# A change to a kernel

A Trainium2 kernel in raw Bass. Each change is traced through the code before it is run; then its result is given, and at the end why.

## The inputs

The reference program's inputs, by name, type and shape:

~~~text
x: float32 [1, 128, 512]
ctx_2048: float32 [1, 12544, 512]
L0_xattn_q_w: float32 [512, 512]
L0_xattn_q_b: float32 [512]
L0_xattn_k_w: float32 [512, 512]
L0_xattn_k_b: float32 [512]
L0_xattn_v_w: float32 [512, 512]
L0_xattn_v_b: float32 [512]
L0_xattn_k_img_w: float32 [512, 512]
L0_xattn_k_img_b: float32 [512]
L0_xattn_v_img_w: float32 [512, 512]
L0_xattn_v_img_b: float32 [512]
L0_xattn_o_w: float32 [512, 512]
L0_xattn_o_b: float32 [512]
L0_xattn_norm_q_w: float32 [512]
L0_xattn_norm_k_w: float32 [512]
L0_xattn_norm_k_img_w: float32 [512]
L0_attn_wq_codes: float32 [512, 2048]
L0_attn_wq_scales: float32 [16, 2048]
L0_attn_bq: float32 [2048]
L0_attn_wk_codes: float32 [512, 2048]
L0_attn_wk_scales: float32 [16, 2048]
L0_attn_bk: float32 [2048]
L0_attn_wv_codes: float32 [512, 2048]
L0_attn_wv_scales: float32 [16, 2048]
L0_attn_bv: float32 [2048]
L0_attn_wo_codes: float32 [2048, 512]
L0_attn_wo_scales: float32 [64, 512]
L0_attn_bo: float32 [512]
L0_ffn_gate_w: float32 [32, 512]
L0_ffn_gate_bias: float32 [32]
L0_ffn_w1: float32 [32, 512, 256]
L0_ffn_w2: float32 [32, 256, 512]
L0_ffn_w3: float32 [32, 512, 256]
L0_ffn_shared_gate: float32 [512, 512]
L0_ffn_shared_up: float32 [512, 512]
L0_ffn_shared_down: float32 [512, 512]
~~~

## The kernel

This version passes the check below. Parts that the changes do not touch are left out, as marked.

~~~python
import concourse.bass as bass
from concourse import mybir
from contextlib import ExitStack
F32 = mybir.dt.float32
F32R = mybir.dt.float32r
ALU = mybir.AluOpType
ACT = mybir.ActivationFunctionType
AX = mybir.AxisListType
P = 128
D = 512
DC = D // P
NH, HD = 16, 32
HC = P // HD
NK = 12544
IMG = 257
GK = 512
GT = GK // P
IT = 3
CD = DC // 2
NPOS = 7
TXT0 = IMG - 1
NG = 1 + (NK - TXT0) // GK
assert TXT0 + (NG - 1) * GK == NK and (IT - 1) * P < IMG <= IT * P
SH, SD = 16, 128
# ... lines 25 to 38 left out
def program(nc, t, out):
    ctx = ExitStack()
    with ctx:
# ... lines 42 to 46 left out
        def semaphore(name):
            return ctx.enter_context(nc.semaphore(name))
# ... lines 49 to 59 left out
        NST = 3
        stk = sb("k_stack", 64 * KB, [P, NH, GK], F32R)
        q_st = [sb(f"q_stack{i}", (96 + 8 * i) * KB, [P, NH, P], F32R) for i in range(2)]
# ... lines 63 to 82 left out
        PT_AT = (184, 186, 188, 174, 198, 200, 202, 204)
        NPT = len(PT_AT)
        pt_sb = [sb(f"pt{i}", at * KB, [P, GK]) for i, at in enumerate(PT_AT)]
        k_bias = [sb(f"k_bias{i}", at * KB, [P, D]) for i, at in enumerate((200, 190))]
        ot_sb = sb("ot_sb", 102 * KB, [P, D])
# ... lines 88 to 91 left out
        ident = sb("ident", 206 * KB, [P, P])
        small = sb("small", 206 * KB + 512, [P, 256])
        cols = iter(range(0, 256, 16))
        nm = [small[:, c:c + NH] for c in (next(cols), next(cols))]
        nm_init, ngm, dm, al = (small[:, c:c + NH] for c in (next(cols), next(cols), next(cols), next(cols)))
        ls = [small[:, c:c + NH] for c in (next(cols), next(cols))]
# ... lines 98 to 103 left out
        rl = small[:, 192:192 + NH]
# ... lines 105 to 109 left out
        TA = 3 * P
# ... lines 111 to 134 left out
        ynt_hi, ynt_lo = (sb(f"ynt_{n}", at * KB, [P, D], F32R) for n, at in (("hi", 200), ("lo", 202)))
# ... lines 136 to 150 left out
        x3t_hi, x3t_lo = (sb(f"x3t_{n}", at * KB, [P, D], F32R) for n, at in (("hi", 192), ("lo", 194)))
# ... lines 152 to 158 left out
        score, sc, gw = (rt[:, i, :] for i in range(3))
# ... lines 160 to 165 left out
        ps = [ctx.enter_context(nc.psum_tensor(f"ps{i}", [P, 512], F32)) for i in range(8)]
        ps_a, ps_t, ps_pt, ps_o = ps[0:2], ps[2], (ps[3], ps[7]), ps[4]
        ps_s = ps[5:7]
        NS = len(ps_s)
        ps_q = (*ps_pt, *ps_s)
# ... lines 171 to 178 left out
        e_dve = semaphore("dve_chain")
        e_lnx, e_lnxt, e_lnxc = semaphore("x_normed"), semaphore("x_normed_t"), semaphore("x_normed_t_stored")
        e_qp, e_qb, e_qsq = semaphore("q_projected"), semaphore("q_biased"), semaphore("q_squared")
        e_q3 = semaphore("q_repeated")
# ... lines 183 to 188 stand in the diff
        e_tt = semaphore("weight_sums")
        e_sum, e_ahi, e_ab = semaphore("key_sums"), semaphore("block_hi"), semaphore("block_split")
        e_pp, e_kpre = semaphore("product_done"), semaphore("first_product_biased")
        e_u2, e_p5 = semaphore("sum_copied"), semaphore("fifth_product_copied")
        e_chi, e_clo = semaphore("cx_hi"), semaphore("cx_lo")
        e_kp, e_vp = semaphore("k_projected"), semaphore("v_projected")
        e_kb, e_sq, e_r, e_kn = semaphore("k_biased"), semaphore("k_squared"), semaphore("k_rms"), semaphore("k_normed")
        e_kt, e_khi, e_klo, e_v = semaphore("k_transposed"), semaphore("kt_hi"), semaphore("kt_lo"), semaphore("v_stored")
        e_stk = [[semaphore(f"keys_stacked{i}_{j}") for j in range(HC)] for i in range(2)]
        e_qk = semaphore("scores")
        e_gm, e_nm, e_exp = semaphore("group_max"), semaphore("running_max"), semaphore("exp")
        e_pta = semaphore("pt_stored_by_scalar")
        e_pt, e_pte, e_pv = semaphore("p_transposed"), semaphore("pt_stored"), semaphore("pv_batch")
        e_dm, e_al, e_l1, e_l2 = semaphore("max_step"), semaphore("alpha"), semaphore("l_scaled"), semaphore("l_added")
        e_osc, e_oc, e_ot, e_oadd = semaphore("o_scaled"), semaphore("ot_stored"), semaphore("o_transposed"), semaphore("o_added")
# ... lines 204 to 219 left out
        e_ss, e_smax, e_sexp, e_sn = semaphore("self_scores"), semaphore("self_max"), semaphore("self_exp"), semaphore("self_normed")
# ... lines 221 to 246 left out
            return (loop or 1 <= s < NG), (loop or s + 1 < NG), (loop or 1 <= s <= NG), (loop or s >= 2)
        NPROD = NPOS * 3 * CD
        SLOTS = NH // 2
# ... lines 250 to 256 stand in the diff
        def score_bank(s, h):
            return (*ps_s, *ps_a)[h % 4] if draining(s, h) else ps_s[h % NS]
# ... lines 259 to 265 stand in the diff
            if not loop and s == 1:
                return 0, IMG
            if not loop and s == 2:
# ... lines 269 to 278 left out
        def _(eng):
            def load_weight(i):
                eng.dma_start(stage[i][:, :, :], wview(t[W_NAMES[i] + "_wt"])).then_inc(e_w[i], 16)
            def load(g, p):
                at = p * CD * P
                first = TXT0 + (g - 1) * GK + at if isinstance(g, int) else bass.ds(g * GK + (TXT0 - GK + at), CD * P)
                keys = slice(first, first + CD * P) if isinstance(g, int) else first
                eng.dma_start(cx[:, :, at:at + CD * P], cxt[:, :, keys]).then_inc(e_c[p], 16)
            def stack(p, image):
                keys = slice(0, IMG + 1 if image else GK)
                for j in range(HC):
                    for r, part in enumerate((kt_hi, kt_lo, kt_hi)):
                        eng.dma_start(stk[r * HD:(r + 1) * HD, p * NH // 2 + j:(p + 1) * NH // 2:HC, keys].bitcast(F32),
                                      part[j * HD:(j + 1) * HD, CD * p:CD * (p + 1), keys].bitcast(F32)).then_inc(e_stk[p][j], 16)
# ... lines 293 to 321 left out
            def step(eng, s, m, loop=False):
                cur, nxt, score, _ = parts(s, loop)
                if score:
# ... lines 325 to 327 left out
                    else:
                        eng.wait_ge(e_qk, (s - 1) * NH)
# ... lines 330 to 341 left out
                if 1 <= s < NG:
                    load_next(s)
                    eng.wait_ge(e_klo, s * GT + GT)
                    if score:
                        eng.wait_ge(e_qk, s * NH - NH // 2)
# ... lines 347 to 368 left out
            eng.wait_ge(e_pv, (NG - 1) * (NH // HC))
            load_matrix("k")
            eng.wait_ge(e_qk, NG * NH)
            load_matrix("v")
            eng.wait_ge(e_pv, NG * (NH // HC))
# ... lines 374 to 397 left out
        def _(eng):
            sel = row_ones[:, :, :]
            eng.memset(sel, 0.0).then_inc(e_pool, 1)
            eng.memset(ident[:, :], 0.0).then_inc(e_pool, 1)
# ... lines 402 to 477 left out
            def step(eng, s, m, loop=False):
                cur, nxt, _, _ = parts(s, loop)
# ... lines 480 to 503 left out
                def split_first(p):
                    free(p, 1)
                    tile1 = cx[:, :, 2 * p * P:(2 * p + 1) * P].rearrange("p (i c) k -> p i c k", i=2)
                    hi, lo = (blk[:, 0:2, part, :].rearrange("p i (c k) -> p i c k", c=CD) for part in range(2))
# ... lines 508 to 569 left out
                if s in (NG - 1, NG):
                    eng.wait_ge(e_al, s - 1)
                    eng.wait_ge(e_oadd, s - 2)
                    o3 = o_st[1][:, :].rearrange("p (h d) -> p h d", h=NH)
                    eng.tensor_tensor(o3, o3, al.unsqueeze(2).broadcast_to((P, NH, HD)), ALU.mult).then_inc(e_osc, 1)
# ... lines 575 to 591 left out
            eng.tensor_scalar(rstd_neg, rstd, -1.0, None, ALU.mult).then_inc(e_rs, 1)
        @block.scalar
        def _(eng):
            copy, exp, square = ACT.Copy, ACT.Exp, ACT.Square
# ... lines 596 to 632 left out
            def stack_queries(i, lo, hi):
                for c in range(lo, hi):
                    eng.wait_ge(e_qt, i * DC + c + 1)
                    eng.activation(q_st[i][0:NST * HD, c * HC:(c + 1) * HC, :],
                                   ps_q[c][0:NST * HD, :].rearrange("p (j q) -> p j q", j=HC), copy).then_inc(e_qst, 1)
            def square_keys(g, j, n):
                eng.wait_ge(e_kb, g * GT + j + 1)
                if g or j:
                    eng.wait_ge(e_sq, g * GT + j)
                eng.activation(squares[:, :], kb[KB_OF[j]][:, :], square, scale=D ** -0.5,
                               accum_out=k_ss[:, j:j + 1]).then_inc(e_sq, n)
            def scale_keys(g, j, n):
                eng.wait_ge(e_r, g * GT + j + 1)
                eng.activation(kb[KB_OF[j]][:, :], kb[KB_OF[j]][:, :], copy, scale=k_r[:, j:j + 1]).then_inc(e_kn, n)
            def keys_high(g, j, n):
                eng.wait_ge(e_kt, g * GT + j + 1)
                eng.activation(kt_hi[:, :, j * P:(j + 1) * P],
                               ps_t[:, :].rearrange("p (c k) -> p c k", c=DC), copy).then_inc(e_khi, n)
            def image():
# ... lines 652 to 660 left out
                eng.activation(q_sq[:, :], qf[:, :], square, scale=D ** -0.5, accum_out=q_ss).then_inc(e_qsq, 1)
# ... lines 662 to 664 left out
                scale_keys(0, *IMAGE_TILES[0])
                split_weight(2)
                square_keys(0, *IMAGE_TILES[1])
                keys_high(0, *IMAGE_TILES[0])
                square_keys(0, *IMAGE_TILES[2])
                scale_keys(0, *IMAGE_TILES[1])
                scale_keys(0, *IMAGE_TILES[2])
                keys_high(0, *IMAGE_TILES[1])
# ... lines 673 to 675 left out
                eng.activation(q_thrice[1][:, :, :].rearrange("p h (r d) -> p h r d", r=NST),
                               qf[:, :].rearrange("p (h d) -> p h d", h=NH).unsqueeze(2).broadcast_to((P, NH, NST, HD)),
                               copy).then_inc(e_q3, 1)
                keys_high(0, *IMAGE_TILES[2])
# ... lines 680 to 690 left out
            def step(eng, s, m, loop=False):
                cur, nxt, score, end = parts(s, loop)
                g = s - 1
                par = m % 2
                lo, hi = mask(s, loop)
                if not loop and s == 0:
                    image()
                    plain_values(0)
                    square_keys(1, 0, 1)
                    plain_values(1)
                    scale_keys(1, 0, 1)
                    split_weight(8)
# ... lines 703 to 710 stand in the diff
                            eng.wait_ge(e_pv, gp * (NH // HC) + (hp - NPT) // HC + 1)
                        n = P * (IT if gp == 0 else GT)
                        eng.activation(pt_sb[hp % NPT][:, 0:n], ps_pt[hp % 2][:, 0:n], copy).then_inc(e_pta, 1)
                def store_product(p, i):
                    dst, done = ((u2_sb, e_u2), (p5_sb, e_p5))[i - 2]
                    eng.wait_ge(e_pp, s * (2 * NPOS) + (NPOS * p + i + 1))
                    if loop or s > 0:
# ... lines 718 to 731 stand in the diff
                def store_attention():
                    eng.wait_ge(e_pv, (s - 2) * (NH // HC) + NH // HC - (1 if s > NG else 0))
                    if s > 2:
                        eng.wait_ge(e_ot, s - 2)
                    if s <= NG:
                        eng.activation(ot_sb[:, :], ps_o[:, :], copy).then_inc(e_oc, 1)
                    else:
                        eng.activation(ot_sb[:, 0:TA], ps_o[:, 0:TA], copy).then_inc(e_oc, 1)
                        eng.wait_ge(e_pv, NG * (NH // HC))
                        eng.activation(ot_sb[:, TA:], ps_s[0][:, 0:P], copy).then_inc(e_oc, 1)
                def slot(j):
                    p, kk = j // (SLOTS // 2) - 1, j % (SLOTS // 2)
                    more = nxt if p == 0 else cur
                    if more and kk == 2:
                        store_product(p, 2)
                    if cur and j == 1:
                        square_keys(s, SQUARE_AT[j], 1)
# ... lines 749 to 755 stand in the diff
                        square_keys(s, SQUARE_AT[j], 1)
                    if cur and j in KT_AT:
                        if j == KT_AT[0]:
                            stacked_last()
                        keys_high(s, KT_AT.index(j), 1)
                    if score:
                        exponential(2 * j)
                    if more and kk == 2:
                        store_product(p, 3)
                    if score:
                        exponential(2 * j + 1)
                    if cur and j in SCALE_AT:
# ... lines 768 to 799 stand in the diff
                if i % NB == 0:
                    eng.wait_ge(e_wl[QKV[i // NB]], 16)
                if i == NWH - 1:
                    eng.wait_ge(e_ap, 1)
                elif i >= NWH:
# ... lines 805 to 808 left out
            eng.activation(xnt[:, 0:TA], ps_t[:, 0:TA], copy).then_inc(e_atc, 1)
            eng.wait_ge(e_at, 2)
            eng.activation(xnt[:, TA:], ps_s[0][:, 0:P], copy).then_inc(e_atc, 1)
# ... lines 812 to 814 left out
            eng.activation(ynt_hi[:, :], ps_t[:, :], copy).then_inc(e_lntc, 1)
# ... lines 816 to 828 left out
            for b in range(NB):
                eng.wait_ge(e_smax, b + 1)
                for i in range(HB):
                    h = b * HB + i
                    eng.activation(sp[:, h * P:(h + 1) * P], ps_sc[b][:, i * P:(i + 1) * P], exp,
                                               bias=s_nb[:, h:h + 1], scale=SD ** -0.5, accum_out=s_sum[:, h:h + 1]).then_inc(e_sexp, 1)
# ... lines 835 to 854 left out
            eng.activation(x3t[:, :], ps_t[:, :], copy).then_inc(e_lntc, 1)
            eng.activation(x3t_hi[:, :], ps_t[:, :], copy).then_inc(e_x3hi, 1)
            eng.wait_ge(e_lg, 1)
            eng.wait_ge(e_rs, 5)
            eng.activation(score, ps_lg[:, 0:NE], exp, scale=rstd_neg).then_inc(e_lge, 1)
# ... lines 860 to 870 left out
        def _(eng):
            n_dve = [0]
            def chain(ins):
                n_dve[0] += 1
                ins.then_inc(e_dve, 1)
                eng.wait_ge(e_dve, n_dve[0])
            n_centered = iter((2, 3))
            def center(dst, src):
# ... lines 879 to 881 left out
                eng.tensor_scalar(dst, src, mv[:, 0:1], None, ALU.subtract).then_inc(e_ln, 1)
            def split_weight(i):
# ... lines 884 to 891 left out
                eng.tensor_tensor(dst, whole, high.bitcast(F32), ALU.subtract).then_inc(e_wlo, 1)
# ... lines 893 to 897 left out
            eng.tensor_tensor(row_lo[:, :], row_sb[:, :], row_hi[:, :].bitcast(F32), ALU.subtract).then_inc(e_rowo, 1)
            eng.wait_ge(e_rs, 1)
            eng.tensor_scalar(ln_x[:, :], x_sb[:, :], mv[:, 0:1], rstd, ALU.subtract, ALU.mult).then_inc(e_lnx, 1)
# ... lines 901 to 903 left out
            def queries_low(i, lo, hi):
                low = slice((NST - 1) * HD, NST * HD)
                for c in range(lo, hi):
                    heads = q_st[i][low, c * HC:(c + 1) * HC, :]
                    eng.wait_ge(e_qst, i * DC + c + 1)
                    eng.tensor_tensor(heads, ps_q[c][low, :].rearrange("p (j q) -> p j q", j=HC), heads.bitcast(F32),
                                      ALU.subtract).then_inc(e_qlo, 1)
            def keys_low(g, j, n):
                part = slice(j * P, (j + 1) * P)
                eng.wait_ge(e_khi, g * GT + j + 1)
                eng.tensor_tensor(kt_lo[:, :, part], ps_t[:, :].rearrange("p (c k) -> p c k", c=DC),
                                  kt_hi[:, :, part].bitcast(F32), ALU.subtract).then_inc(e_klo, n)
            def image():
# ... lines 917 to 921 left out
                eng.tensor_tensor(qf[:, :], ps_s[0][:, :], q_rows[:, 0, :], ALU.add).then_inc(e_qb, 1)
# ... lines 923 to 929 left out
                eng.tensor_tensor(q_thrice[0][:, :, :].rearrange("p h (r d) -> p h r d", r=NST), by_stack(qn[:, :]),
                                  by_stack(q_rows[:, 2, :]), ALU.mult).then_inc(e_qh, 1)
# ... lines 932 to 936 left out
                eng.tensor_tensor(qf[:, :], qn[:, :], q_rows[:, 3, :], ALU.mult).then_inc(e_qh, 1)
# ... lines 938 to 954 left out
            def step(eng, s, m, loop=False):
                cur, nxt, score, end = parts(s, loop)
                g = s - 1
                par = m % 2
                lo, hi = mask(s, loop)
# ... lines 960 to 982 left out
                def values(p, k):
                    v = v_second[par][k] if p < 0 else v_first[(m + 1) % 3][k]
                    done(s, p, 4 if k else 5)
                    if k:
                        eng.wait_ge(e_p5, s * 2 + p)
                        if loop or s >= 2:
                            eng.wait_ge(e_pv, (s - 1) * (NH // HC))
# ... lines 990 to 997 stand in the diff
                            eng.wait_ge(e_pv, gp * (NH // HC) + (hp - NPT) // HC + 1)
                        n = P * (IT if gp == 0 else GT)
                        eng.tensor_copy(pt_sb[hp % NPT][:, 0:n], ps_pt[hp % 2][:, 0:n]).then_inc(e_pte, 1)
                def maximum(h):
                    old = nm_init if (not loop and s in (1, 2)) else nm[par]
                    eng.wait_ge(e_qk, g * NH + h + 1)
                    eng.tensor_reduce(ngm[:, h:h + 1], score_bank(s, h)[:, lo:hi], AX.X, ALU.max, negate=True).then_inc(e_gm, 1)
                    eng.wait_ge(e_gm, g * NH + h + 1)
                    eng.tensor_tensor(nm[1 - par][:, h:h + 1], ngm[:, h:h + 1], old[:, h:h + 1], ALU.min).then_inc(e_nm, 1)
                    if h == NH - 1:
                        eng.wait_ge(e_nm, g * NH + NH)
# ... lines 1009 to 1014 stand in the diff
                        eng.wait_ge(e_l2, (s - 2))
                        eng.wait_ge(e_oadd, (s - 2))
# ... lines 1017 to 1022 stand in the diff
                    if not loop and s == NG + 1:
                        eng.wait_ge(e_img, 3)
# ... lines 1025 to 1030 stand in the diff
                        eng.tensor_tensor(o3, o3, al.unsqueeze(2).broadcast_to((P, NH, HD)), ALU.mult).then_inc(e_osc, 1)
                def add_attention():
                    eng.wait_ge(e_ot, (s - 2) + 1)
                    eng.wait_ge(e_osc, (s - 2) + 1)
                    if not loop and s == NG + 1:
                        for i, (src, part) in enumerate(((ps_t[:, 0:TA], slice(0, TA)), (ps_s[1][:, 0:P], slice(TA, D)))):
                            n = (part.stop - part.start) // HD
                            heads = rl[:, part.start // HD:part.stop // HD].unsqueeze(2).broadcast_to((P, n, HD))
                            dst = o_st[0][:, part]
                            eng.wait_ge(e_ot, NG + i)
                            chain(eng.tensor_tensor(dst.rearrange("p (h d) -> p h d", h=n), src.rearrange("p (h d) -> p h d", h=n),
                                                    heads, ALU.mult))
                            eng.tensor_tensor(dst, dst, o_st[1][:, part], ALU.add).then_inc(e_osum, 1)
                    else:
                        eng.tensor_tensor(o_st[st][:, :], ps_t[:, :], o_st[st][:, :], ALU.add).then_inc(e_oadd, 1)
                def slot(j):
                    p, kk = j // (SLOTS // 2) - 1, j % (SLOTS // 2)
                    more = nxt if p == 0 else cur
                    if cur and j == 0 and s > 1:
                        second_key_tile(s - 1, 0)
                    if cur and j == 4:
                        second_key_tile(s, -1)
                    if s == 1 and j == 1:
                        eng.wait_ge(e_wlo, 9)
                    if more and kk == 1:
                        first_key_tile(p)
                    if more and kk == 3:
# ... lines 1058 to 1070 stand in the diff
                        first_key_tile_started(p)
                    if more and kk == 3:
# ... lines 1073 to 1106 stand in the diff
                eng.tensor_tensor(self_block(weight_lo, i), self_block(weight, i), weight_hi[i % NWH][:, :, :].bitcast(F32),
                                  ALU.subtract).then_inc(e_slo, 1)
            self_low(0)
            self_low(1)
# ... lines 1111 to 1115 left out
            def add_bias(n, b):
                part = qkv[n][:, b * 512:(b + 1) * 512]
                eng.wait_ge(e_bias[n], 16)
                eng.wait_ge(e_pj, NB * QKV.index(n) + b + 1)
                eng.wait_ge(e_rs, 3)
                eng.scalar_tensor_tensor(part, ps_pj[b % 2][:, :], rstd, part, ALU.mult, ALU.add).then_inc(e_pjb, 1)
            eng.wait_ge(e_lntc, 1)
            eng.tensor_tensor(ynt_lo[:, :], ps_t[:, :], ynt_hi[:, :].bitcast(F32), ALU.subtract).then_inc(e_ylo, 1)
# ... lines 1124 to 1128 left out
            chain(eng.tensor_tensor(x1[:, :], x1[:, :], bo_row[:, :], ALU.add))
            add_bias("v", 0)
            for b in range(NB):
# ... lines 1132 to 1134 left out
                chain(eng.tensor_reduce(s_max[:, hs], bank, AX.X, ALU.max))
                eng.tensor_scalar(s_nb[:, hs], s_max[:, hs], -SD ** -0.5, None, ALU.mult).then_inc(e_smax, 1)
            self_low(3 * NB - 1)
            for b in range(NB):
# ... lines 1139 to 1142 left out
                chain(eng.reciprocal(s_rec[:, hs], s_sum[:, hs]))
                part = sp[:, b * 512:(b + 1) * 512].rearrange("p (h k) -> p h k", h=HB)
                eng.tensor_tensor(part, part, s_rec[:, hs].unsqueeze(2).broadcast_to((P, HB, P)), ALU.mult).then_inc(e_sn, 1)
            def up_low(n):
                eng.wait_ge(e_13hi, n + 1)
                eng.tensor_tensor(w13_lo[n % 2][:, :, :], slot[n % NR][:, 0:DC, :], w13_hi[n % 2][:, :, :].bitcast(F32),
                                  ALU.subtract).then_inc(e_13lo, 1)
            def down_low(n):
                eng.wait_ge(e_2hi, n + 1)
                eng.tensor_tensor(w2_lo[n % 2][:, :, :], slot[n % NR][:, DC:, :], w2_hi[n % 2][:, :, :].bitcast(F32),
                                  ALU.subtract).then_inc(e_2lo, 1)
# ... lines 1154 to 1160 left out
            eng.tensor_tensor(x3t_lo[:, :], ps_t[:, :], x3t_hi[:, :].bitcast(F32), ALU.subtract).then_inc(e_x3lo, 1)
# ... lines 1162 to 1191 left out
            eng.tensor_scalar(gw, gw, wrec, RSCALE, ALU.mult, ALU.mult).then_inc(e_gw, 1)
            eng.wait_ge(e_gw, 1)
            for n in range(NX):
# ... lines 1195 to 1198 left out
                eng.scalar_tensor_tensor(m_h[n % 2][:, :], ps_h[n % 2][:, NF:2 * NF], g, m_a[n % 2][:, :],
                                         ALU.mult, ALU.mult).then_inc(e_hid, 1)
# ... lines 1201 to 1206 left out
                eng.tensor_tensor(m_lo[n % 2][:, :], ps_ht[n % 2][:, 0:NF], m_hi[n % 2][:, :].bitcast(F32),
                                  ALU.subtract).then_inc(e_mlo, 1)
# ... lines 1209 to 1211 left out
        def _(eng):
            def transposes(dst, src, n=DC):
                for c in range(n):
                    last = eng.transpose(dst[:, c * P:(c + 1) * P], src[:, c * P:(c + 1) * P], ident[:, :])
                return last
# ... lines 1217 to 1247 left out
            def image():
# ... lines 1249 to 1259 left out
                def transpose_keys(j):
                    eng.wait_ge(e_kn, j + 1)
                    if j:
                        eng.wait_ge(e_klo, j)
                    transposes(ps_t, kb[j]).then_inc(e_kt, IMAGE_TILES[j][1])
# ... lines 1265 to 1296 left out
            def step(eng, s, m, loop=False):
                cur, nxt, score, end = parts(s, loop)
                g = s - 1
                par = m % 2
                qi = 0 if (not loop and s == 1) else 1
# ... lines 1302 to 1304 left out
                def begin(p, i):
# ... lines 1306 to 1311 left out
                    elif i == 1:
                        eng.wait_ge(e_kb, before)
                    elif i == 2:
                        eng.wait_ge(e_kpre, s * 2 + p)
                    elif i == 3:
                        eng.wait_ge(e_kb, before + 1)
                    elif i == 4:
                        eng.wait_ge(e_u2, s * 2 + p)
                    elif i == 5:
# ... lines 1321 to 1323 left out
                def products_of_pair(p, kk):
                    for at in range(*PROD[kk:kk + 2]):
                        i, x = divmod(at, 3 * CD)
# ... lines 1327 to 1334 left out
                def transpose_keys(j):
                    eng.wait_ge(e_kn, s * GT + j + 1)
                    if j == 0 and (loop or s > 2):
                        eng.wait_ge(e_oadd, (s - 2))
# ... lines 1339 to 1346 stand in the diff
                        eng.wait_ge(e_kb if h == 10 else e_v, NG * GT)
                    elif draining(s, h) and (s, h) not in ((NG - 1, 8), (NG - 1, 9)):
                        eng.wait_ge(e_exp, g * NH + h + 1 - 4)
# ... lines 1350 to 1359 stand in the diff
                            go, ho = behind(gp, hp, 2)
                            dve = stored_by_dve(go, ho)
                            eng.wait_ge(e_pte if dve else e_pta, stored(dve, go, ho))
                        transposes(ps_pt[hp % 2], p_sb[hp % NP], IT if gp == 0 else GT).then_inc(e_pt, 1)
                def weigh_values(gp, hp):
                    for dve, e in ((True, e_pte), (False, e_pta)):
                        eng.wait_ge(e, stored(dve, gp, hp))
                    if hp == HC - 1:
                        eng.wait_ge(e_v, gp * GT + GT)
                        if gp > 0:
                            eng.wait_ge(e_oc, gp)
                    c = hp // HC
                    back = s - gp
# ... lines 1373 to 1387 stand in the diff
                    eng.wait_ge(e_oc, (s - 2) + 1)
                    if cur:
                        eng.wait_ge(e_klo, s * GT + GT)
                    transposes(ps_t, ot_sb).then_inc(e_ot, 1)
                def slot(j):
                    p, kk = j // (SLOTS // 2) - 1, j % (SLOTS // 2)
# ... lines 1394 to 1400 stand in the diff
                        transpose_attention()
                    if score:
                        products_of_queries(2 * j)
                        products_of_queries(2 * j + 1)
                    if j in PV_AT and (score if j == PV_AT[1] else end):
                        for c in range(NH // HC // 2):
# ... lines 1407 to 1434 stand in the diff
            eng.wait_ge(e_osum, 2)
            eng.transpose(ps_s[0][:, 0:P], o_st[0][:, TA:], ident[:, :]).then_inc(e_at, 1)
            eng.wait_ge(e_wo, 16)
            for c in range(DC):
                eng.wait_ge(e_atc, 1 if c < TA // P else 2)
# ... lines 1440 to 1442 left out
            transposes(ps_t, yn).then_inc(e_lnt, 1)
            eng.wait_ge(e_lntc, 1)
            def project(n, b):
                i = QKV.index(n) * NB + b
# ... lines 1447 to 1460 left out
            def transpose_heads(n, b):
                i = QKV.index(n) * NB + b
# ... lines 1463 to 1477 left out
            def weigh_values(b):
                eng.wait_ge(e_sptc, b + 1)
                eng.wait_ge(e_pjb, 2 * NB + b + 1)
                for h in range(b * HB, (b + 1) * HB):
                    part = slice(h * P, (h + 1) * P)
                    last = eng.matmul(ps_sc[b][:, (h % HB) * P:(h % HB + 1) * P], sv[:, part], spt[:, part], start=True, stop=True)
                last.then_inc(e_so, 1)
# ... lines 1485 to 1512 left out
            transposes(ps_t, x3).then_inc(e_lnt, 1)
# ... lines 1514 to 1520 left out
            def expert_up(n):
# ... lines 1522 to 1524 left out
                hi, lo, h = w13_hi[n % 2], w13_lo[n % 2], ps_h[n % 2][:, :]
# ... lines 1526 to 1600 left out
~~~

## The check

Each version is built for the chip and then run in the instruction-level simulator with its race detector on. The run must end, and the outputs must be finite and agree with the reference within bounds. A version can fail by a data race, a semaphore race, a deadlock, NaN or inf, wrong values, a read of memory that it has not written, or a refusal by the build. The simulator fills memory that was never written with NaN and refuses most reads of bytes that still belong to an earlier tile.

## Change 1, to the kernel above

~~~diff
--- before.py
+++ after.py
@@ -183,6 +183,7 @@
         e_qh, e_qt, e_qst, e_qlo = semaphore("q_scaled"), semaphore("q_transposed"), semaphore("q_stacked"), semaphore("q_low_stacked")
         e_pz = semaphore("p_tails_zeroed")
         e_at, e_atc, e_ap = semaphore("attention_t"), semaphore("attention_t_stored"), semaphore("attention_projected")
+        e_dm2, e_al2 = semaphore("last_differences"), semaphore("last_scales")
         e_whi, e_wlo = semaphore("w_hi_split"), semaphore("w_lo_split")
         e_cx, e_cx0 = semaphore("image_loaded"), semaphore("first_tile_loaded")
         e_c = [semaphore(f"keys_loaded{i}") for i in range(2)]
@@ -250,7 +251,9 @@
         PROD = (0, 12, 18, 30, NPROD)
         PV_AT, KT_AT, OT_AT = (1, 5), (2, 3, 4, 5), 6
         SQUARE_AT, SCALE_AT = {0: 1, 1: 2, 4: 3}, {1: 1, 2: 2, 4: 3}
-        BY_DVE, BY_DVE_LAST = (0, 2, 8, 10), (0, 1, 7, 8, 10, 15)
+        BY_DVE = (0, 2, 8, 10)
+        BY_DVE_LAST = {NG - 2: (0, 2, 6, 8, 10, 12, 14), NG - 1: (0, 2, 4, 5, 6, 8, 10, 11, 12, 14)}
+        LAST_ORDER = (0, 4, 1, 5, 2, 6, 3, 7, 8, 9, 10, 11, 12, 13, 14, 15)
         LAG = 3
         def draining(s, h):
             return s >= NG or (s == NG - 1 and h >= NH // 2)
@@ -259,7 +262,9 @@
         def behind(g, h, lag):
             return (g, h - lag) if h >= lag else (g - 1, h - lag + NH)
         def stored_by_dve(g, h):
-            return h in (BY_DVE if g < NG - 2 else BY_DVE_LAST)
+            return h in BY_DVE_LAST.get(g, BY_DVE)
+        def head_at(g, x):
+            return LAST_ORDER[x] if g == NG - 1 else x
         def stored(dve, g, h):
             return sum(stored_by_dve(i, x) == dve for i in range(g + 1) for x in range(NH if i < g else h + 1))
         def mask(s, loop):
@@ -703,8 +708,7 @@
                     return
                 if not loop and s == 1:
                     eng.wait_ge(e_wlo, 8)
-                def store(h, lag):
-                    gp, hp = behind(g, h, lag)
+                def store(gp, hp):
                     if not stored_by_dve(gp, hp) and (score if gp == g else end):
                         eng.wait_ge(e_pt, gp * NH + hp + 1)
                         if gp > 0 or hp >= NPT:
@@ -718,14 +722,19 @@
                         eng.wait_ge(e_v, s * GT + (2 * p + GT))
                     eng.activation(dst[:, :], ps_a[(p + i + 1) % 2][:, :], copy).then_inc(done, 1)
                 def exponential(h):
-                    eng.wait_ge(e_nm, g * NH + h + 1)
+                    col = head_at(g, h)
+                    if g == NG - 1:
+                        eng.wait_ge(e_gm, g * NH + h + 1)
+                    else:
+                        eng.wait_ge(e_nm, g * NH + h + 1)
                     if loop or g > 0 or h >= NP:
                         eng.wait_ge(e_pt, g * NH + h + 1 - NP)
                     pb = p_sb[h % NP]
                     if not loop and s == 2:
                         eng.activation(pb[:, 0:1], zero_col, copy).then_inc(e_mask, 1)
                     eng.activation(pb[:, lo:hi], score_bank(s, h)[:, lo:hi], exp,
-                                              bias=nm[1 - par][:, h:h + 1], accum_out=ls[1 - par][:, h:h + 1]).then_inc(e_exp, 1)
+                                   bias=(ngm if g == NG - 1 else nm[1 - par])[:, col:col + 1],
+                                   accum_out=ls[1 - par][:, col:col + 1]).then_inc(e_exp, 1)
                 def stacked_last():
                     for e in (*e_stk[0], *e_stk[1]):
                         eng.wait_ge(e, s * (16 * NST))
@@ -749,7 +758,7 @@
                     if nxt and j == 5:
                         square_keys(s + 1, 0, 1)
                     for h in (2 * j, 2 * j + 1):
-                        store(h, LAG)
+                        store(*behind(g, h, LAG))
                     if end and j == 2:
                         store_attention()
                     if cur and j in (0, 4):
@@ -768,32 +777,46 @@
                         scale_keys(s, SCALE_AT[j], 1)
                     if nxt and j == 6:
                         scale_keys(s + 1, 0, 1)
-                def drain(h):
-                    if cur and h == 8:
+                def drain_keys(j):
+                    if j == 4:
+                        square_keys(s, 3, 1)
                         keys_high(s, 2, 1)
-                        square_keys(s, 3, 1)
-                    if end and s >= NG and h == 7:
+                        store(g, 5)
+                    if j == 6:
+                        keys_high(s, 3, 1)
+                    exponential(2 * j)
+                    if j == 4:
+                        scale_keys(s, 3, 1)
+                    if j > 4:
+                        store(g, 2 * j - 3)
+                    exponential(2 * j + 1)
+                def drain(j):
+                    if j < 2:
+                        store(g - 1, 2 * j + 13)
+                    if j == 3:
                         store_attention()
-                    if score:
-                        exponential(h)
-                    if cur and h == 8:
-                        scale_keys(s, 3, 1)
-                    if cur and h in (8, 9):
-                        store(h, LAG)
-                    if cur and h == 10:
-                        keys_high(s, 3, 1)
-                    if s >= NG or h > 9:
-                        store(h, 2)
-                for j in range(SLOTS):
-                    if draining(s, 2 * j):
-                        drain(2 * j)
-                        drain(2 * j + 1)
+                    exponential(2 * j)
+                    if j >= 2:
+                        store(g, 2 * j - 4)
+                        store(g, 2 * j - 3)
+                    exponential(2 * j + 1)
+                if s == NG + 1:
+                    store(g - 1, 13)
+                    store(g - 1, 15)
+                    store_attention()
+                for j in range(SLOTS if s <= NG else 0):
+                    if s == NG:
+                        drain(j)
+                    elif draining(s, 2 * j):
+                        drain_keys(j)
                     else:
                         slot(j)
                 if score:
                     eng.wait_ge(e_dm, g + 1)
                     if loop or g > 0:
                         eng.wait_ge(e_osc, g)
+                    if s == NG:
+                        eng.activation(ls[par], ls[par], exp).then_inc(e_al2, 1)
                     eng.activation(al, dm, exp).then_inc(e_al, 1)
             steps(eng, step)
             def self_high(i):
@@ -990,8 +1013,7 @@
                     else:
                         eng.wait_ge(e_u2, s * 2 + p)
                     eng.tensor_tensor(v[:, :], bank(p, 4 if k else 5), (p5_sb if k else u2_sb)[:, :], ALU.add).then_inc(e_v, 1)
-                def store(h, lag):
-                    gp, hp = behind(g, h, lag)
+                def store(gp, hp):
                     if stored_by_dve(gp, hp) and (score if gp == g else end):
                         eng.wait_ge(e_pt, gp * NH + hp + 1)
                         if gp > 0 or hp >= NPT:
@@ -1009,6 +1031,19 @@
                         if loop or s >= 2:
                             eng.wait_ge(e_al, g)
                         eng.tensor_tensor(dm, nm[1 - par], old, ALU.subtract).then_inc(e_dm, 1)
+                def last_maximum(x):
+                    h = head_at(g, x)
+                    eng.wait_ge(e_qk, g * NH + x + 1)
+                    eng.tensor_reduce(ngm[:, h:h + 1], score_bank(s, x)[:, lo:hi], AX.X, ALU.max, negate=True).then_inc(e_gm, 1)
+                def last_differences():
+                    new, old = nm[1 - par], nm[par]
+                    eng.wait_ge(e_gm, g * NH + NH)
+                    eng.tensor_tensor(new, ngm, old, ALU.min).then_inc(e_nm, 1)
+                    eng.wait_ge(e_nm, g * NH + 1)
+                    eng.wait_ge(e_al, g)
+                    eng.wait_ge(e_l2, s - 1)
+                    eng.tensor_tensor(ls[par], new, ngm, ALU.subtract).then_inc(e_dm2, 1)
+                    eng.tensor_tensor(dm, new, old, ALU.subtract).then_inc(e_dm, 1)
                 def scale_sums():
                     eng.wait_ge(e_al, (s - 2) + 1)
                     if loop or s > 2:
@@ -1017,6 +1052,9 @@
                     eng.tensor_tensor(l_st[st], l_st[st], al, ALU.mult).then_inc(e_l1, 1)
                     eng.wait_ge(e_exp, (s - 2) * NH + NH)
                     eng.wait_ge(e_l1, (s - 2) + 1)
+                    if s == NG + 1:
+                        eng.wait_ge(e_al2, 1)
+                        chain(eng.tensor_tensor(ls[par], ls[par], ls[1 - par], ALU.mult))
                     eng.tensor_tensor(l_st[st], l_st[st], ls[par], ALU.add).then_inc(e_l2, 1)
                 def scale_attention():
                     o3 = by_head(o_st[st])
@@ -1025,6 +1063,7 @@
                         eng.wait_ge(e_l2, NG)
                         chain(eng.reciprocal(rl, l_st[1]))
                         chain(eng.tensor_tensor(ngm, al, rl, ALU.mult))
+                        chain(eng.tensor_tensor(rl, ls[1 - par], rl, ALU.mult))
                         chain(eng.tensor_tensor(o3, o3, ngm.unsqueeze(2).broadcast_to((P, NH, HD)), ALU.mult))
                         eng.tensor_tensor(o_st[1][:, :], o_st[1][:, :], o_st[0][:, :], ALU.add).then_inc(e_osc, 1)
                     elif s < NG - 1:
@@ -1058,13 +1097,13 @@
                         values(p, 1)
                     for h in (2 * j, 2 * j + 1):
                         if j not in PV_AT:
-                            store(h, LAG)
+                            store(*behind(g, h, LAG))
                     if score:
                         maximum(2 * j)
                         maximum(2 * j + 1)
                     for h in (2 * j, 2 * j + 1):
                         if j in PV_AT:
-                            store(h, LAG)
+                            store(*behind(g, h, LAG))
                     if cur and j in KT_AT:
                         keys_low(s, KT_AT.index(j), 1)
                     if more and kk == 0:
@@ -1073,34 +1112,55 @@
                         values(p, 0)
                     if s == 1 and j == 0:
                         split_weight(8)
-                    if end and s < NG - 1 and j == 1:
+                    if end and j == 1:
                         scale_sums()
                     if end and s < NG - 1 and j == 2:
                         scale_attention()
                     if end and j == OT_AT:
                         add_attention()
-                def drain(h):
-                    if cur and h == 8:
+                def drain_keys(j):
+                    if j == 4:
                         second_key_tile(s, -1)
+                    maximum(2 * j)
+                    if j == 4:
                         keys_low(s, 2, 1)
-                    if score:
-                        maximum(h)
-                    if cur and h == 10:
+                    if j == 6:
                         keys_low(s, 3, 1)
-                    store(h, 4)
-                    if s == NG - 1 and h == 8:
+                    if j > 4:
+                        store(g, 2 * j - 4)
+                    maximum(2 * j + 1)
+                    if j == 5:
                         eng.reciprocal(rl, l_st[0]).then_inc(e_irl, 1)
-                    if end and h == 12:
+                    if j == 7:
+                        add_attention()
+                def drain(j):
+                    if j < 2:
+                        store(g - 1, 2 * j + 12)
+                    last_maximum(2 * j)
+                    if j >= 2:
+                        store(g, 2 * j - 4)
+                    last_maximum(2 * j + 1)
+                    if j >= 2:
+                        store(g, 2 * j - 3)
+                    if j == 2:
                         scale_sums()
-                        scale_attention()
-                    if end and h == 14:
+                    if j == 5:
                         add_attention()
-                for j in range(SLOTS):
-                    if draining(s, 2 * j):
-                        drain(2 * j)
-                        drain(2 * j + 1)
+                if s == NG + 1:
+                    store(g - 1, 14)
+                    scale_sums()
+                    scale_attention()
+                    add_attention()
+                for j in range(SLOTS if s <= NG else 0):
+                    if s == NG:
+                        drain(j)
+                    elif draining(s, 2 * j):
+                        drain_keys(j)
                     else:
                         slot(j)
+                if s == NG:
+                    store(g, 12)
+                    last_differences()
             steps(eng, step)
             def self_low(i):
                 eng.wait_ge(e_shi, i + 1)
@@ -1339,8 +1399,9 @@
                     eng.wait_ge(e_klo, s * GT + j)
                     transposes(ps_t, kb[KB_OF[j]]).then_inc(e_kt, 1)
                 def products_of_queries(h):
-                    if h % (NH // 2) < HC:
-                        eng.wait_ge(e_stk[h // (NH // 2)][h % HC], s * (16 * NST))
+                    head = head_at(g, h)
+                    if head % (NH // 2) < HC:
+                        eng.wait_ge(e_stk[head // (NH // 2)][head % HC], s * (16 * NST))
                     if not loop and s == 1 and h == 0:
                         eng.wait_ge(e_qlo, 2 * DC)
                     if s == NG - 1 and h in (10, 11):
@@ -1350,10 +1411,9 @@
                     elif loop or g > 0 or h >= NS:
                         eng.wait_ge(e_exp, g * NH + h + 1 - NS)
                     n = IMG + 1 if (not loop and g == 0) else GK
-                    eng.matmul(score_bank(s, h)[:, 0:n], q_st[qi][0:NST * HD, h, :], stk[0:NST * HD, h, 0:n],
+                    eng.matmul(score_bank(s, h)[:, 0:n], q_st[qi][0:NST * HD, head, :], stk[0:NST * HD, head, 0:n],
                                          start=True, stop=True).then_inc(e_qk, 1)
-                def transpose_probabilities(h, lag):
-                    gp, hp = behind(g, h, lag)
+                def transpose_probabilities(gp, hp):
                     if score if gp == g else end:
                         eng.wait_ge(e_exp, gp * NH + hp + 1)
                         if gp > 0 or hp >= 2:
@@ -1373,15 +1433,12 @@
                     vb = v_first[(m - back) % 3] + v_second[(m - back) % 2]
                     nk = IT if gp == 0 else GT
                     into = ps_s[0][:, 0:P] if s == NG + 1 and c == TA // P else ps_o[:, c * P:(c + 1) * P]
-                    if s == NG + 1 and c == TA // P:
-                        eng.wait_ge(e_oc, NG)
-                        transposes(ps_t, ot_sb, TA // P).then_inc(e_ot, 1)
                     for k in range(nk):
                         for jp in range(HC):
                             head = c * HC + jp
                             last = eng.matmul(into[jp * HD:(jp + 1) * HD, :],
                                               vb[k][:, head * HD:(head + 1) * HD],
-                                              pt_sb[head % NPT][:, k * P:(k + 1) * P],
+                                              pt_sb[[head_at(gp, x) for x in range(NH)].index(head) % NPT][:, k * P:(k + 1) * P],
                                               start=(k == 0), stop=(k == nk - 1))
                     last.then_inc(e_pv, 1)
                 def transpose_attention():
@@ -1394,7 +1451,7 @@
                     if s == 1 and j == 1:
                         eng.wait_ge(e_pz, 1)
                     for h in (2 * j, 2 * j + 1):
-                        transpose_probabilities(h, LAG)
+                        transpose_probabilities(*behind(g, h, LAG))
                     if cur and j in KT_AT:
                         transpose_keys(KT_AT.index(j))
                     if end and j == OT_AT:
@@ -1407,28 +1464,58 @@
                             weigh_values(*behind(g, 2 * j, 7 - HC * c))
                     if nxt if p == 0 else cur:
                         products_of_pair(p, kk)
-                def drain(h):
-                    if cur and h == 8:
+                def drain_keys(j):
+                    if j == 6:
+                        transpose_keys(3)
+                    products_of_queries(2 * j)
+                    products_of_queries(2 * j + 1)
+                    if j == 6:
+                        weigh_values(g, HC - 1)
+                        weigh_values(g, 2 * HC - 1)
+                    if j > 4:
+                        transpose_probabilities(g, 2 * j - 4)
+                    transpose_probabilities(g, 2 * j - 3)
+                    if j == 4:
                         transpose_keys(2)
-                    if score:
-                        products_of_queries(h)
-                    transpose_probabilities(h, LAG)
-                    if cur and h == 10:
-                        transpose_keys(3)
-                    gp, hp = behind(g, h, 6)
-                    if hp % HC == HC - 1 and (score if gp == g else end):
-                        weigh_values(gp, hp)
-                    if end and h == 12 and s <= NG:
+                    if j == 7:
                         transpose_attention()
-                    if end and h == 12 and s == NG + 1:
-                        eng.wait_ge(e_oc, NG + 1)
-                        eng.transpose(ps_s[1][:, 0:P], ot_sb[:, TA:], ident[:, :]).then_inc(e_ot, 1)
-                for j in range(SLOTS):
-                    if draining(s, 2 * j):
-                        drain(2 * j)
-                        drain(2 * j + 1)
+                def drain(j):
+                    if j < 2:
+                        transpose_probabilities(g - 1, 2 * j + 12)
+                        transpose_probabilities(g - 1, 2 * j + 13)
+                    if j == 2:
+                        weigh_values(g - 1, 3 * HC - 1)
+                        weigh_values(g - 1, 4 * HC - 1)
+                    products_of_queries(2 * j)
+                    products_of_queries(2 * j + 1)
+                    if j == 6:
+                        weigh_values(g, HC - 1)
+                        weigh_values(g, 2 * HC - 1)
+                    if j >= 2:
+                        transpose_probabilities(g, 2 * j - 4)
+                        transpose_probabilities(g, 2 * j - 3)
+                    if j == 4:
+                        transpose_attention()
+                def last_values():
+                    transpose_probabilities(g - 1, 12)
+                    transpose_probabilities(g - 1, 13)
+                    weigh_values(g - 1, 3 * HC - 1)
+                    transpose_probabilities(g - 1, 14)
+                    transpose_probabilities(g - 1, 15)
+                    weigh_values(g - 1, 4 * HC - 1)
+                    eng.wait_ge(e_oc, NG)
+                    transposes(ps_t, ot_sb, TA // P).then_inc(e_ot, 1)
+                    eng.wait_ge(e_oc, NG + 1)
+                    eng.transpose(ps_s[1][:, 0:P], ot_sb[:, TA:], ident[:, :]).then_inc(e_ot, 1)
+                for j in range(SLOTS if s <= NG else 0):
+                    if s == NG:
+                        drain(j)
+                    elif draining(s, 2 * j):
+                        drain_keys(j)
                     else:
                         slot(j)
+                if s == NG + 1:
+                    last_values()
             steps(eng, step)
             eng.wait_ge(e_osum, 1)
             transposes(ps_t, o_st[0], TA // P).then_inc(e_at, 1)
~~~

### Trace

1. The diff, hunk by hunk.
- Semaphores `e_dm2`, `e_al2` added.
- `BY_DVE_LAST` becomes per group (NG-2, NG-1); `LAST_ORDER`, `head_at` give group NG-1 an interleaved head order.
- Scalar: `store(gp, hp)`; `exponential` uses `e_gm` and `ngm` in the last group; `drain` splits into `drain_keys` (s = NG-1) and `drain` (s = NG), with a tail for s = NG+1; `ls[par]` is exponentiated in place.
- Vector: `last_maximum`, `last_differences`, changed `scale_sums`, `scale_attention` and drains.
- Tensor: `products_of_queries` selects `head`; `weigh_values` finds its `pt_sb` slot by position; drains are rewritten; `last_values` is added.

2. Constants. TXT0 = 256, so NG = 1 + 12288/512 = 25. s = 24 handles g = 23 (heads 8 to 15 draining), s = 25 handles g = 24 in the new order, s = 26 only finishes. HC = 4, NPT = 8, NH = 16. In g = 24, positions 0..7 hold heads 0, 4, 1, 5, 2, 6, 3, 7; positions 8..15 hold heads 8..15. All 16 heads occur once.

3. Query products at s = 25. `q_st[qi][..., head, :]` and `stk[..., head, 0:n]` agree on the head. The bank goes by position: ps5, ps6, ps0, ps1 for h % 4. The wait `e_exp >= g*NH + h + 1 - 4` protects reuse: position 12 goes to ps5 only after the exponential of position 8, which itself waited on `e_gm` of position 8. Both readers are therefore done. Closed.

4. Exponential at s = 25. Bias is `ngm[:, col]` with col = head, and `last_maximum` writes column `head_at(g, x)` after `e_qk >= g*NH + x + 1`. Exponential h waits for `e_gm >= g*NH + h + 1`, so its column is written. The sum goes to `ls[1 - par][:, col]`, also by head. Closed.

5. Can a store overwrite a `pt_sb` slot still being read? Position 9 goes to slot 1, which held head 4 of batch 1, while the store waits only for `e_pv >= 24*4 + (9-8)//4 + 1 = 97`, batch 0. It also waits `e_pt >= 24*16 + 10`. On the tensor queue position 9 is transposed at j = 6, after both `weigh_values(g, HC - 1)` and `weigh_values(g, 2 * HC - 1)`. The Trainium skill's TensorE page says matmuls start and complete in program order, so that `e_pt` value implies both batches have finished. Closed by this order.

6. Does each weighing wait for the slots it reads? `weigh_values(g, 3)` at s = 25, j = 6 runs
`eng.wait_ge(e, stored(dve, gp, hp))` with hp = 3. `stored` counts positions 0..3: in g = 24, positions 0 and 2 by vector, 1 and 3 by scalar. The matmuls for c = 0 read heads 0..3 through `pt_sb[[head_at(gp, x) for x in range(NH)].index(head) % NPT]`, that is positions 0, 2, 4 and 6. Positions 4 and 6 are outside the count.

7. Do earlier tensor waits cover positions 4 and 6? `transpose_probabilities` waits for the store two positions behind. By j = 5 positions 6 and 7 have been transposed, having waited for the stores of 4 and 5. Position 4 is covered. Position 6 would be covered by the transpose of position 8, which comes at j = 6 after both weighings.

8. Do the other waits cover position 6? `products_of_queries(12)` and `(13)` at j = 6 wait for the exponentials of positions 8 and 9. Exponential 9 waits on `e_gm` of position 9, which the vector engine issues at j = 4. The vector store of position 6 is `store(g, 2 * j - 4)` at j = 5, after `last_maximum(10)`, so later than that maximum. `hp == HC - 1` adds `e_v >= 24*4 + 4` and `e_oc >= 24`; `e_oc` comes from the scalar `store_attention` at j = 3, which knows nothing of position 6. The call `weigh_values(g, 7)` does count positions 0..7, but it stands after batch 0.

9. Consequence. Position 6 is in `BY_DVE_LAST[NG - 1]`, so the vector engine copies into `pt_sb[6]` with `e_pte`, while the tensor engine reads `pt_sb[6]` for head 3 with nothing ordering the two. The slot previously held position 14 of g = 23, finite data, so a read that comes early would give wrong numbers rather than NaN. The race detector sees an unordered write and read on every schedule.

10. Does a deadlock come first? At s = 25 the tensor queue transposes g = 23's positions 12 and 13 before its first products; these need stores 10 and 11, issued at s = 24, j = 7. Positions 14 and 15 at j = 1 need stores 12 and 13, which vector and scalar issue at their j = 0. The weighing at j = 2 needs stores 14 and 15, issued at their j = 1. `store_attention` at scalar j = 3 needs `e_pv >= 96`, reached at tensor j = 2; `transpose_attention` at j = 4 needs the resulting `e_oc = 24`. Group 24's stores of positions 4..7 need `e_pv >= 96`, already reached. No cycle is seen.

11. End of step 25. `last_differences` writes `ls[par]` after `e_l2 >= 24`, given by `scale_sums` at j = 2. The scalar engine then exponentiates `ls[par]` after waiting for `e_dm >= 25`, while the write signals `e_dm2`, which no printed line waits on; only the following vector instruction signals `e_dm`. That leans on in-order vector completion and is a weaker, second question. At s = 26 `ls[1 - par]` is that factor and `ls[par]` the sums; `e_al2` is awaited before the product, and `rl` is scaled by the same factor. The arithmetic exp(m - M) is right. No operand form here is illegal for its engine.

12. Weighing. No printed line blocks the run before step 25, where batch 0 of the last group reads head 3's transposed probabilities with no wait reaching their store. This is certain in the ordering graph, whatever the timing, and outranks the `e_dm2` question. The forecast is a data race on `pt_sb[6]` between the vector copy and the tensor matmul.

Verdict before the run: it fails with a data race (chance of passing: 5 in 100).

### Result

The version failed with a data race.

~~~text
RaceCondition: Single-core race (core 0)
WRITE(pt6_111) without proper synchronization with prior op READ(pt6_111) which is PE instruction #6112, but this WRITE is only synchronized with PE instructions through #6102.
Prior Instruction I-20095 :  PE Matmult out=[dt.float32@ps4_set+49152:[[512, 32], [1, 128]]] in=[dt.float32@pt6_111_set:[[512, 128], [1, 128]], dt.float32@v_first0_0_67_set+96:[[512, 128], [1, 32]]] start_tensor_calc=True stop_tensor_calc=False tile_size=(128, 32) tile_position=(0, 96) 
Current Instruction I-10817 : DVE TensorCopy wait:S[pv_batch]>=96 out=[dt.float32@pt6_111_set:[[512, 128], [1, 512]]] in=[dt.float32@ps3_set:[[512, 128], [1, 512]]]  update:S[pt_stored]++1
~~~

## Trying a fix

Step 9 found it, from the count in step 6. The prior READ, PE #6112, is batch 0 taking head 3 from `pt6`. The WRITE is position 6's `tensor_copy`, waiting `pv_batch` >= 96. The weighing's store count must reach position 6; step 10's other counts stay.

~~~diff
--- before.py
+++ after.py
@@ -1424,5 +1424,5 @@
                 def weigh_values(gp, hp):
                     for dve, e in ((True, e_pte), (False, e_pta)):
-                        eng.wait_ge(e, stored(dve, gp, hp))
+                        eng.wait_ge(e, stored(dve, gp, max(hp, 2 * HC - 2) if gp == NG - 1 else hp))
                     if hp == HC - 1:
                         eng.wait_ge(e_v, gp * GT + GT)
~~~

Batch 0 of group 24 now waits for the vector stores of positions 4, 5 and 6, which cover all its slots; batches 1 to 3 keep their counts. Store 6 needs only products up to 10, its transpose and `e_pv` 96, all issued before this wait, so no cycle appears. The remaining risk is the unawaited `e_dm2`, should the detector not accept the later `e_dm`, or another fault in steps 25 and 26. Chance of passing: 82 in 100.

The patched version passed the check.

The pass confirms that a count through position 6 ends the race and adds no deadlock; the patched version was not run on a chip. It cures the fault: position 6 is the last slot that batch 0 reads, so no needed overlap is given up. The forecast's "needs only products up to 10" is false: ahead of store 6 the vector queue also passes `scale_sums`, which waits for `e_al` 24 and group 23's exponentials. Both stand before this wait, so there is still no cycle.

## Why change 1 failed

The rule comes from the code: a read needs the store of each slot it reads. `stored(dve, gp, hp)` counts stores by position, while `weigh_values` names heads. In the old kernel head equalled position, so counting to the batch's last head covered the whole batch. `LAST_ORDER` broke that equality for heads 1 to 6.

A chip is exposed too: engines synchronise only through semaphores (Trainium skill, architecture page), so head 3 can be weighed with position 14 of group 23's finite contents.

The trace in hindsight. Steps 6 to 9 decided it: the count to position 3 against reads at 0, 2, 4 and 6, then the search for another wait reaching position 6.

Step 5's ordering by the tensor queue holds on the code, and the patched version passed with those `e_pv` waits unchanged. Step 11's remark that "no printed line waits on" `e_dm2` is correct; the check accepted the patched version with `e_dm2` still unawaited, `e_dm` being signalled by the next vector instruction. Step 10's absence of a deadlock fits the pass.

To carry over. When a change reorders work so that buffer slots follow position while loops still name heads, recount every stored-so-far wait in positions, for each slot the batch reads and not only its last head.
